# A change to a kernel

A Trainium2 kernel in Tile. Each change is traced through the code before it is run; then its result is given, and at the end why.

## The inputs

From the reference program:

~~~python
kernel_name = 'mk_conv_seq_d2_conv_nchw512_f4ee38'
~~~

The reference program's inputs, by name, type and shape:

~~~text
x: float32 [8, 512, 32, 32]
L0_conv_gn_weight: float32 [512]
L0_conv_gn_bias: float32 [512]
L0_conv_w_qkv: float32 [1536, 512]
L0_conv_b_qkv: float32 [1536]
L0_conv_w_proj: float32 [512, 512]
L0_conv_b_proj: float32 [512]
L1_conv_gamma: float32 [512]
L1_conv_beta: float32 [512]
L1_conv_q_w: float32 [512, 512]
L1_conv_q_b: float32 [512]
L1_conv_k_w: float32 [512, 512]
L1_conv_k_b: float32 [512]
L1_conv_v_w: float32 [512, 512]
L1_conv_v_b: float32 [512]
L1_conv_p_w: float32 [512, 512]
L1_conv_p_b: float32 [512]
~~~

## The kernel

This version passes the check below. Parts that the changes do not touch are left out, as marked.

~~~python
from contextlib import ExitStack
import concourse.bass as bass
import concourse.tile as tile
from concourse import mybir
from concourse.bass import ds, ts
from concourse.masks import make_identity
from concourse._compat import with_exitstack
F32 = mybir.dt.float32
I32 = mybir.dt.int32
AF = mybir.ActivationFunctionType
ALU = mybir.AluOpType
# ... lines 12 to 18 stand in the diff
def two_attention_blocks_kernel(
    ctx: ExitStack,
    tc: tile.TileContext,
    x: bass.AP,
# ... lines 23 to 26 left out
):
    nc = tc.nc
    B, C, T = x.shape
    KC = C // P
    HT = T // 2
    NS = T // P
    const = ctx.enter_context(tc.tile_pool(name="const", bufs=1))
    small = ctx.enter_context(tc.tile_pool(name="small", bufs=3))
    par = const.tile([P, 4 * len(PARAMS)], F32, name="par")
    nc.scalar.dma_start(par, params)
    gm = const.tile([P, 2, P], F32, name="gm")
    nc.scalar.dma_start(gm, gmat.rearrange("l p m -> p l m"))
    ident = const.tile([P, P], F32, name="ident")
    make_identity(nc, ident)
    ones = const.tile([P, P], F32, name="ones")
    nc.vector.memset(ones, 1.0)
# ... lines 43 to 48 left out
    def matmul(*args, **kw):
        tc.keep_in_program_order(nc.tensor.matmul(*args, **kw))
    def transpose(*args):
        tc.keep_in_program_order(nc.tensor.transpose(*args))
    def pcols(name):
        i = 4 * PARAMS.index(name)
        return par[:, i : i + 4]
    def pcol(name, c):
        return pcols(name)[:, c : c + 1]
    ubias = const.tile([P, KC], F32, name="ubias")
    obias = [const.tile([P, KC], F32, name=f"obias{i}") for i in range(2)]
    dram = ctx.enter_context(tc.tile_pool(name="dram", bufs=1, space=bass.MemoryType.DRAM))
    products = {n: dram.tile([C, C], F32, name=f"product_{n}") for n in "mz"}
    weights = {"q": w[0], "k": w[1], "v": w[2], "p": w[3], **products}
    class GroupNorm:
        def __init__(self, layer, uid):
            self.layer, self.uid = layer, uid
            self.mv = small.tile([P, KC, 2], F32, tag="mv", name=f"mv_{uid}")
            self.st = [None] * KC
        def half_stats(self, c, half, xh):
            if self.st[c] is None:
                self.st[c] = small.tile([P, 2, 6], F32, tag="bnst", bufs=4, name=f"bnst_{self.uid}_{c}")
            nc.vector.bn_stats(self.st[c][:, half, :], xh)
        def end_stats(self, c):
            nc.vector.bn_aggr(self.mv[:, c, :], self.st[c])
        def stats(self, c, xt):
            for i in range(2):
                self.half_stats(c, i, xt[:, ts(i, HT)])
# ... lines 77 to 83 stand in the diff
            nc.vector.tensor_sub(d, mean, self.gmean)
            d2 = small.tile([P, KC], F32, tag="d2", name=f"d2_{self.uid}")
            nc.vector.tensor_mul(d2, d, d)
# ... lines 87 to 93 stand in the diff
            nc.gpsimd.tensor_tensor(rstd, ve, mhalf, ALU.pow)
            self.s = small.tile([P, KC], F32, tag="s", name=f"s_{self.uid}")
            nc.vector.tensor_mul(self.s, rstd, pcols(f"gn_w{self.layer}"))
# ... lines 97 to 99 left out
            nc.vector.tensor_sub(self.b, pcols(f"gn_b{self.layer}"), ms)
        def apply(self, engine, dst, src, c):
            s, b = self.s[:, c : c + 1], self.b[:, c : c + 1]
            if engine is nc.scalar:
                nc.scalar.activation(dst, src, AF.Identity, bias=b, scale=s)
            else:
                engine.tensor_scalar(dst, src, s, b, ALU.mult, ALU.add)
    def left_sums(lo, hi, s124, add, sub):
        n = len(lo)
        s1, s2, s4 = ([f(j) for j in range(n)] for f in s124)
        a11, a21, a12, a22 = [l[0] for l in lo], [l[1] for l in lo], [h[0] for h in hi], [h[1] for h in hi]
        steps = [lambda j=j: add(s1[j], a21[j], a22[j]) for j in range(n)]
        steps += [lambda j=j: sub(s2[j], s1[j], a11[j]) for j in range(n)]
        steps += [lambda j=j: sub(a21[j], a11[j], a21[j]) for j in range(n)]
        steps += [lambda j=j: sub(s4[j], a12[j], s2[j]) for j in range(n)]
        return {1: a11, 2: a12, 3: s4, 4: a22, 5: s1, 6: s2, 7: a21}, steps
    def right_sums(lo, hi, t124, sub):
        n = len(lo)
        t1, t2, t4 = ([f(j) for j in range(n)] for f in t124)
        b11, b12, b21, b22 = [l[0] for l in lo], [l[1] for l in lo], [h[0] for h in hi], [h[1] for h in hi]
        steps = []
        for j in range(n):
            steps.append(lambda j=j: sub(t1[j], b12[j], b11[j]))
            steps.append(lambda j=j: sub(t2[j], b22[j], t1[j]))
            steps.append(lambda j=j: sub(b12[j], b22[j], b12[j]))
            steps.append(lambda j=j: sub(t4[j], b21[j], t2[j]))
        return {1: b11, 2: b21, 3: b22, 4: t4, 5: t1, 6: t2, 7: b12}, steps
    def main_path(ctx):
        big = ctx.enter_context(tc.tile_pool(name="big", bufs=NBIG))
        wpool = ctx.enter_context(tc.tile_pool(name="wpool", bufs=3))
        upool = ctx.enter_context(tc.tile_pool(name="upool", bufs=1))
        rpool = ctx.enter_context(tc.tile_pool(name="rpool", bufs=2))
        rowpool = ctx.enter_context(tc.tile_pool(name="rows", bufs=3, space=bass.MemoryType.DRAM))
        spool = ctx.enter_context(tc.tile_pool(name="spill", bufs=2, space=bass.MemoryType.DRAM))
        ps_sc = ctx.enter_context(tc.tile_pool(name="ps_sc", bufs=3, space=bass.MemoryType.PSUM))
        ps_acc = ctx.enter_context(tc.tile_pool(name="ps_acc", bufs=2, space=bass.MemoryType.PSUM))
        def big_tile(name, shape=(P, T)):
            return big.tile(list(shape), F32, tag="big", name=name)
        def pair_tile(name):
            return big_tile(name, (P, 2, HT))
        def acc_tile(name):
            return ps_acc.tile([P, HT], F32, tag="acc", name=name)
        def sc_tile(name):
            return ps_sc.tile([P, 2, HT], F32, tag="sc", name=name)
        def load_x(b, c, what):
            t = big_tile(f"{what}_{b}_{c}")
            nc.sync.dma_start(t, x[b, c * P : (c + 1) * P, :])
            return t
        background = []
# ... lines 149 to 169 stand in the diff
                    elif p == 2:
                        done(i, 0, 0, ps["a"][:, i, :], None)
                    elif p == 6:
                        upper(u2, i, "u")
                    elif p == 7:
                        upper(u3, i, "w")
                        done(i, 1, 1, ps["c"][:, i, :], u3[i])
                    elif p == 4:
# ... lines 178 to 188 stand in the diff
        def prepare(n):
            t = wpool.tile([P, 7, 2, C // 2], F32, tag="w", name=f"prepare_{n}")
            half = lambda kh, mh: weights[n][ts(kh, C // 2), ts(mh, C // 2)].rearrange("(k p) m -> p k m", p=P)
            f = weight_factors(t)
            for p, kh, mh in ((1, 0, 0), (7, 0, 1), (4, 1, 1), (2, 1, 0)):
                nc.sync.dma_start(f[p], half(kh, mh))
            _, steps = left_sums(
# ... lines 196 to 198 left out
            return t, steps
# ... lines 200 to 205 left out
        def load_weight():
            if uses:
                n = uses.pop(0)
                t = wpool.tile([P, 7, 2, C // 2], F32, tag="w", name=f"w_{n}_{len(uses)}")
                nc.sync.dma_start(t, wdram[n])
                loaded.append((n, t))
        def weight(n):
            name, t = loaded.pop(0)
            assert name == n
            return weight_factors(t)
        def image_factors(h, uid):
            tiles = [pair_tile(f"t{i}_{uid}") for i in (1, 2, 4)]
            halves = lambda t: (t[:, :HT], t[:, HT:])
            return right_sums(
                [halves(t) for t in h[:2]], [halves(t) for t in h[2:]],
                [lambda j, t=t: t[:, j, :] for t in tiles], nc.vector.tensor_sub,
            )
# ... lines 223 to 236 stand in the diff
            def done(i, r, c, ps, u):
                dst = out[2 * c + i][:, :, ts(r, C // 2)]
                src = ps.rearrange("p (a b) -> p a b", a=2)
                if u is None:
                    nc.scalar.copy(dst, src)
                else:
                    nc.vector.tensor_add(dst, src, u.rearrange("p (a b) -> p a b", a=2))
            wino(name, mm, done, **kw)
            return out
        def biased(out, bias):
            def done(i, r, c, ps, u):
                oc = 2 * r + i
                dst = out[oc][:, ts(c, HT)]
                if u is None:
                    nc.scalar.activation(dst, ps, AF.Identity, bias=bias[:, oc : oc + 1])
                else:
                    nc.vector.scalar_tensor_tensor(dst, ps, bias[:, oc : oc + 1], u, ALU.add, ALU.add)
            return done
        def channel_tiles(name):
            return [big_tile(f"{name}_{c}") for c in range(KC)]
        def conv(wf, hf, bias, name, **kw):
            out = channel_tiles(name)
# ... lines 259 to 270 stand in the diff
            nc.gpsimd.tensor_tensor(all_recs, all_recs, rc, ALU.add)
            rows = rowpool.tile([2, 4, P], F32, tag="rows", name=f"rows_{uid}")
            nc.sync.dma_start(rows.rearrange("j i n -> i j n"), rc[0:P:32, :, :])
            if across:
                r = pair_tile(f"r_{uid}")
                for j in range(2):
                    row = rows[j : j + 1].rearrange("j i n -> j (i n)")
                    nc.sync.dma_start(r[:, j, :], row.to_broadcast([P, HT]))
            else:
                r = rpool.tile([P, HT], F32, tag="r", name=f"r_{uid}")
                for j in range(2):
                    row = rows[j : j + 1].rearrange("j i n -> j (i n)")
                    nc.sync.dma_start(r[ts(j, 64), :], row.to_broadcast([64, HT]))
# ... lines 284 to 336 stand in the diff
            flat = total.rearrange("p a b -> p (a b)")
            scale = C**-0.5
            tiles = {}
            halves = lambda t: (t[:, :HT], t[:, HT:])
            ef = {p: [] for p in range(1, 8)}
# ... lines 342 to 348 stand in the diff
                    s = 4 * c + 2 * j + i
                    dst = e[s][:, ts(r, HT)]
                    if u is None:
                        nc.scalar.activation(dst, ps, AF.Exp, scale=scale)
                    else:
                        nc.vector.tensor_add(dst, ps, u)
                        nc.scalar.activation(dst, dst, AF.Exp, scale=scale)
                    if (r, c) == (1, 0):
                        if s == 0:
                            background.append(lambda: nc.gpsimd.tensor_copy(flat, e[0]))
                        else:
                            background.append(lambda: nc.vector.tensor_add(flat, flat, e[s]))
                    elif (r, c) == (0, 1):
                        background.append(lambda: nc.vector.tensor_add(flat, flat, e[s]))
                        if i == 1:
                            t = [pair_tile(f"t{n}_{uid}_{j}") for n in (1, 2, 4)]
                            fs, steps = right_sums(
                                [halves(e[2 * j + n]) for n in range(2)], [halves(e[4 + 2 * j + n]) for n in range(2)],
                                [lambda n, t=t: t[:, n, :] for t in t], nc.vector.tensor_sub,
                            )
                            for p in fs:
                                ef[p] += fs[p]
                            background.extend(steps)
                wino(f"sc_{uid}_{j}", mm, done)
            return e, total, ef
# ... lines 374 to 380 stand in the diff
                oc = 2 * row + i
                o = upool.tile([P, HT], F32, tag="o", bufs=2, name=f"o_{uid}_{oc}_{c}")
                if u is None:
                    nc.vector.tensor_mul(o, ps, r[:, c, :])
                else:
                    nc.vector.tensor_add(o, ps, u)
                    nc.vector.tensor_mul(o, o, r[:, c, :])
                xh = xt[oc][:, ts(c, HT)]
                nc.vector.scalar_tensor_tensor(xh, o, obias[1][:, oc : oc + 1], xh, ALU.add, ALU.add)
                nc.sync.dma_start(out[b, oc * P : (oc + 1) * P, ts(c, HT)], xh)
            wino(f"av_{uid}", mm, done, hooks=hooks)
        def raw(n, i):
            ts_ = [pair_tile(f"raw{n}_{h}") for h in range(2)]
            for h in range(2):
                nc.sync.dma_start(ts_[h], w[i, ts(h, C // 2), :].rearrange("(kc p) o -> p kc o", p=P))
            return [ts_[kc // 2][:, kc % 2, :] for kc in range(KC)]
        def natural(wt, nm):
            ts_ = [pair_tile(f"nat{nm}_{h}") for h in range(2)]
            t = [ts_[o // 2][:, o % 2, :] for o in range(KC)]
# ... lines 400 to 406 stand in the diff
                    nc.scalar.copy(t[o], pt)
            return t
        def product(lhs, rhs, nm):
            ts_ = [pair_tile(f"prod{nm}_{h}") for h in range(2)]
# ... lines 411 to 417 stand in the diff
        def bias_product(dst, lhs, vec, add, nm):
# ... lines 419 to 425 stand in the diff
                    nc.vector.tensor_copy(dst[:, oc : oc + 1], ps[:, 0:1])
                else:
                    nc.vector.tensor_add(dst[:, oc : oc + 1], ps[:, 0:1], pcol(add, oc))
        def prologue():
# ... lines 430 to 432 left out
            first = {n: prepare(n) for n in "vqk"}
            wk = natural(raw_k, "k")
            wq = natural(raw_q, "q")
            norm = GroupNorm(0, "0_0")
            for c in range(KC):
                norm.stats(c, h0[c])
            product(wq, wk, "m")
            norm.group_mean(acc_tile("gmean_0_0")[:, :KC])
            bias_product(ubias, wk, "bq1", None, "u")
            norm.affine(acc_tile("gvar_0_0")[:, :KC])
            for c in range(KC):
                norm.apply(nc.scalar if c % 2 else nc.gpsimd, h0[c], h0[c], c)
            raw_v = raw("v", 6)
            raw_p = raw("p", 7)
            hf, steps = image_factors(h0, "h0_0")
            for n in "vqk":
                background.extend(first[n][1][:2])
                if n == "v":
# ... lines 451 to 456 stand in the diff
            x1 = [load_x(1, c, "x1") for c in range(KC)] if B > 1 else []
            norm1 = GroupNorm(0, "0_1")
# ... lines 459 to 464 stand in the diff
            bias_product(obias[1], raw_p, "bv1", "bp1", "o")
            bias_product(obias[0], raw("p0", 3), "bv0", "bp0", "o0")
            later = []
            for n in "pmz":
                t, steps = prepare(n)
                later.append(steps)
                later.append([lambda n=n, t=t: keep(n, t), load_weight])
            return v, q, k, norm1, later
        v, q, k, norm0, later = prologue()
        for b in range(B):
            more = b + 1 < B
            extra = [[] for _ in range(2 * 2 * KC)]
            for i, fs in enumerate(later):
                extra[i] += fs
            later = []
            if more:
                h0 = [load_x(b + 1, c, "h0") for c in range(KC)]
                hf0, steps = image_factors(h0, f"h0_{b + 1}")
                for c in range(KC):
# ... lines 484 to 502 stand in the diff
                run_background(len(background))
            norm1 = GroupNorm(1, f"1_{b}")
            def residual(i, r, c, ps, u):
                oc = 2 * r + i
                xh = xt[oc][:, ts(c, HT)]
                nc.vector.scalar_tensor_tensor(xh, ps, obias[0][:, oc : oc + 1], xh, ALU.add, ALU.add)
                if u is not None:
                    nc.vector.tensor_add(xh, xh, u)
# ... lines 511 to 519 stand in the diff
            affine = lambda: norm1.affine(acc_tile(f"gvar_1_{b}")[:, :KC])
            def normed():
# ... lines 522 to 542 stand in the diff
                [halves(t) for t in g[:2]], [halves(t) for t in g[2:]],
                [lambda j, t=t: t[:, j, :] for t in stiles], nc.vector.tensor_add, nc.vector.tensor_sub,
            )
            background.extend(steps)
            e, total, ef = scores1(b, gf, hf1, f"1_{b}")
            if b + 2 < B:
                norm0 = GroupNorm(0, f"0_{b + 2}")
                for c in range(KC):
                    def ahead(c=c, b=b):
                        norm0.stats(c, load_x(b + 2, c, "ahead"))
                    background.append(ahead)
# ... lines 554 to 561 stand in the diff
            stiles = [big_tile(f"sz{i}_{b}", (P, 2, 2, C // 2)) for i in (1, 2, 4)]
            halves = lambda t: (t[:, :, : C // 2], t[:, :, C // 2 :])
            zf, steps = left_sums(
                [halves(t) for t in z[:2]], [halves(t) for t in z[2:]],
                [lambda j, t=t: t[:, j, :, :] for t in stiles], nc.vector.tensor_add, nc.vector.tensor_sub,
            )
            background.extend(steps)
            hooks = [[] for _ in range(7)]
            if b + 2 < B:
                hooks[0].append(lambda: norm0.affine(acc_tile(f"gvar_0_{b + 2}")[:, :KC]))
            if more:
                q, k, v = ([None] * KC for _ in range(3))
                def fetch(i, c):
                    t = (pair_tile if i == 2 else big_tile)(f"{'qkv'[i]}0_{b + 1}_{c}_again")
                    nc.sync.dma_start(t.rearrange("p a b -> p (a b)") if i == 2 else t, spill[i, c])
# ... lines 577 to 584 stand in the diff
        ):
            extreme = small.tile([P, 1], F32, tag="extreme", name=f"extreme{i}")
            nc.vector.tensor_reduce(extreme, t, AX.XY, op)
            nc.vector.tensor_scalar(good[:, i : i + 1], extreme, limit, None, within)
# ... lines 589 to 595 stand in the diff
        qkpool = ctx.enter_context(tc.tile_pool(name="gqka", bufs=1))
        work = ctx.enter_context(tc.tile_pool(name="gwork", bufs=2))
        ps_sc = ctx.enter_context(tc.tile_pool(name="gps_sc", bufs=2, space=bass.MemoryType.PSUM))
        ps_acc = ctx.enter_context(tc.tile_pool(name="gps_acc", bufs=2, space=bass.MemoryType.PSUM))
        wpool = ctx.enter_context(tc.tile_pool(name="gw", bufs=2))
        def weight(n):
            t = wpool.tile([P, KC, C], F32, tag="w", name=f"g_w_{n}")
            nc.sync.dma_start(t, weights[n].rearrange("(kc p) o -> p kc o", p=P))
            return t
        def acc_tile(name):
            return ps_acc.tile([P, HT], F32, tag="acc", name=name)
        def normed(layer, xt):
            norm = GroupNorm(layer, f"general_{layer}")
            for c in range(KC):
                norm.stats(c, xt[c])
            norm.group_mean(acc_tile(f"g_gmean_{layer}")[:, :KC])
            norm.affine(acc_tile(f"g_gvar_{layer}")[:, :KC])
            h = [imgs.tile([P, T], F32, tag=f"h{c}", name=f"g_h{layer}_{c}") for c in range(KC)]
# ... lines 614 to 616 left out
        def by_channel(wt, h, biases, name):
            t = [qkpool.tile([P, T], F32, tag=f"{name}{oc}", name=f"g_{name}_{oc}") for oc in range(KC)]
            for oc in range(KC):
                for th in range(2):
                    ps = acc_tile(f"g_ps_{name}_{oc}_{th}")
                    for kc in range(KC):
                        nc.tensor.matmul(
                            ps, wt[:, kc, ts(oc, P)], h[kc][:, ts(th, HT)], start=(kc == 0), stop=(kc == KC - 1)
                        )
                    nc.vector.tensor_scalar(t[oc][:, ts(th, HT)], ps, biases[:, oc : oc + 1], None, ALU.add)
            return t
        def by_token(wt, h, name):
            t = qkpool.tile([P, NS, C], F32, tag="v", name=f"g_{name}")
            for s in range(NS):
                ps = acc_tile(f"g_ps_{name}_{s}")
                for kc in range(KC):
                    nc.tensor.matmul(ps, h[kc][:, ts(s, P)], wt[:, kc, :], start=(kc == 0), stop=(kc == KC - 1))
                nc.vector.tensor_copy(t[:, s, :], ps)
            return t
        def softmax_transposed(score, scale, uid):
            sc = ps_sc.tile([P, T], F32, tag="sc", name=f"g_sc_{uid}")
            for sh in range(2):
                score(sc[:, ts(sh, HT)], sh)
            top = work.tile([P, 1], F32, tag="top", name=f"g_top_{uid}")
            nc.vector.tensor_reduce(top, sc, AX.X, ALU.max)
            ntop = work.tile([P, 1], F32, tag="ntop", name=f"g_ntop_{uid}")
            nc.vector.tensor_scalar(ntop, top, -scale, None, ALU.mult)
            e = work.tile([P, T], F32, tag="e", name=f"g_e_{uid}")
            rsum = work.tile([P, 1], F32, tag="rsum", name=f"g_rsum_{uid}")
            nc.scalar.activation(e, sc, AF.Exp, bias=ntop, scale=scale, accum_out=rsum)
# ... lines 647 to 649 left out
            eT = work.tile([P, NS, P], F32, tag="eT", name=f"g_eT_{uid}")
            for g in range(NS // 4):
                pt = acc_tile(f"g_tr_{uid}_{g}")
                for j in range(4):
                    nc.tensor.transpose(pt[:, ts(j, P)], e[:, ts(4 * g + j, P)], ident)
                nc.vector.tensor_copy(eT[:, ts(g, 4), :], pt.rearrange("p (a b) -> p a b", a=4))
# ... lines 656 to 659 left out
        h = normed(0, xt)
        q = by_channel(weight("q"), h, pcols("bq0"), "q")
        k = by_channel(weight("k"), h, pcols("bk0"), "k")
        v = by_token(weight("v"), h, "v0")
        a = [qkpool.tile([P, T], F32, tag=f"a{c}", name=f"g_a_{c}") for c in range(KC)]
        for hp in range(KC):
            for t in range(NS):
                ps = acc_tile(f"g_av0_{hp}_{t}")
                for j in range(2):
                    rows = slice(j * 64, (j + 1) * 64)
                    def score(dst, sh, rows=rows):
                        nc.tensor.matmul(dst, q[hp][rows, ts(t, P)], k[hp][rows, ts(sh, HT)], start=True, stop=True)
                    eT = softmax_transposed(score, (C // 8) ** -0.5, f"0_{hp}_{t}_{j}")
                    for s in range(NS):
                        nc.tensor.matmul(
                            ps[rows, :P], v[:, s, hp * P + j * 64 : hp * P + (j + 1) * 64], eT[:, s, :],
                            start=(s == 0), stop=(s == NS - 1),
                        )
                nc.vector.tensor_copy(a[hp][:, ts(t, P)], ps[:, :P])
        wp = weight("p")
        for oc in range(KC):
            for th in range(2):
                ps = acc_tile(f"g_ps_p_{oc}_{th}")
                for kc in range(KC):
                    nc.tensor.matmul(
                        ps, wp[:, kc, ts(oc, P)], a[kc][:, ts(th, HT)], start=(kc == 0), stop=(kc == KC - 1)
                    )
                xh = xt[oc][:, ts(th, HT)]
                nc.vector.scalar_tensor_tensor(xh, ps, obias[0][:, oc : oc + 1], xh, ALU.add, ALU.add)
        h = normed(1, xt)
        g = by_channel(weight("m"), h, ubias, "q")
        z = by_token(weight("z"), h, "z1")
        for t in range(NS):
            def score(dst, sh):
                for kc in range(KC):
                    nc.tensor.matmul(
                        dst, g[kc][:, ts(t, P)], h[kc][:, ts(sh, HT)], start=(kc == 0), stop=(kc == KC - 1)
                    )
            eT = softmax_transposed(score, C**-0.5, f"1_{t}")
            for c in range(KC):
                ps = acc_tile(f"g_av1_{t}_{c}")
                for s in range(NS):
                    nc.tensor.matmul(
                        ps[:, :P], z[:, s, ts(c, P)], eT[:, s, :], start=(s == 0), stop=(s == NS - 1)
                    )
                xq = xt[c][:, ts(t, P)]
                nc.vector.scalar_tensor_tensor(xq, ps[:, :P], obias[1][:, c : c + 1], xq, ALU.add, ALU.add)
# ... lines 707 to 715 left out
def kernel(**inputs):
# ... lines 717 to 720 left out
    B, C, H, W = x.shape
    NH, KC = 8, C // P
    w0 = np.asarray(inputs["L0_conv_w_qkv"]).reshape(NH, 3, C // NH, C).transpose(1, 3, 0, 2).reshape(3, C, C)
    b0 = np.asarray(inputs["L0_conv_b_qkv"]).reshape(NH, 3, C // NH).transpose(1, 0, 2).reshape(3, C)
# ... lines 725 to 733 left out
    for i, n in enumerate((C // 32, C // 8)):
        for g in range(P // n):
            gmat[i, g * n : (g + 1) * n, g * n : (g + 1) * n] = 1.0 / n
    arrays = {
        "in_x": np.ascontiguousarray(x.reshape(B, C, H * W)),
# ... lines 739 to 743 left out
    args = [nc.dram_tensor(n, a.shape, mybir.dt.from_np(a.dtype), kind="ExternalInput").ap() for n, a in arrays.items()]
    args.append(nc.dram_tensor("out", (B, C, H * W), F32, kind="ExternalOutput").ap())
# ... lines 746 to 748 left out
    return np.asarray(r.results[0]["out"]).reshape(B, C, H, W)
~~~

## The check

Each version is built for the chip and then run in the instruction-level simulator with its race detector on. The run must end, and the outputs must be finite and agree with the reference within bounds. A version can fail by a data race, a semaphore race, a deadlock, NaN or inf, wrong values, a read of memory that it has not written, or a refusal by the build. The simulator fills memory that was never written with NaN and refuses most reads of bytes that still belong to an earlier tile. Tile gives a tile its slot at its first write; tiles of one tag take their slots in the order in which the code first writes them, while other ready work may be reordered; a deadlock over slots is found when the kernel is built.

## Change 1, to the kernel above

~~~diff
--- before.py
+++ after.py
@@ -12,7 +12,7 @@
 AX = mybir.AxisListType
 P = 128
 EPS = 1e-5
-NBIG = 33
+NBIG = 32
 RECIPROCALS_MIN, RECIPROCALS_MAX = 1e-20, 1e20
 PARAMS = ["gn_w0", "gn_b0", "bq0", "bk0", "bv0", "bp0", "gn_w1", "gn_b1", "bq1", "bk1", "bv1", "bp1"]
 @with_exitstack
@@ -77,7 +77,7 @@
             self.end_stats(c)
         def group_mean(self, ps):
             mean, var = self.mv[:, :, 0], self.mv[:, :, 1]
-            nc.tensor.matmul(ps, gm[:, self.layer, :], mean, start=True, stop=True)
+            matmul(ps, gm[:, self.layer, :], mean, start=True, stop=True)
             self.gmean = small.tile([P, KC], F32, tag="gmean", name=f"gmean_{self.uid}")
             nc.vector.tensor_copy(self.gmean, ps)
             d = small.tile([P, KC], F32, tag="d", name=f"d_{self.uid}")
@@ -87,7 +87,7 @@
             self.dv = small.tile([P, KC], F32, tag="dv", name=f"dv_{self.uid}")
             nc.vector.tensor_add(self.dv, d2, var)
         def affine(self, ps):
-            nc.tensor.matmul(ps, gm[:, self.layer, :], self.dv, start=True, stop=True)
+            matmul(ps, gm[:, self.layer, :], self.dv, start=True, stop=True)
             ve = small.tile([P, KC], F32, tag="ve", name=f"ve_{self.uid}")
             nc.vector.tensor_scalar(ve, ps, EPS, None, ALU.add)
             rstd = small.tile([P, KC], F32, tag="rstd", name=f"rstd_{self.uid}")
@@ -149,21 +149,25 @@
         def run_background(n):
             for _ in range(min(n, len(background))):
                 background.pop(0)()
-        def wino(uid, mm, done, order=(1, 2, 6, 5, 7, 4, 3), hooks=(), back=2):
+        tail = []
+        def finish():
+            while tail:
+                tail.pop(0)()
+        def wino(uid, mm, done, hooks=(), after=(), back=2):
             hooks = list(hooks)
             ps, t1, u2, u3 = {}, {}, {}, {}
             bank = {1: "a", 2: "a", 6: "b", 7: "b", 4: "b", 5: "c", 3: "c"}
-            ran = set()
             def u_tile(what, i):
-                return upool.tile([P, HT], F32, tag=f"{what}{i}", name=f"{what}{i}_{uid}")
+                return upool.tile([P, HT], F32, tag=f"{what}{i}", bufs=2 if what == "t" else 1, name=f"{what}{i}_{uid}")
             def upper(t, i, what):
                 t[i] = u_tile(what, i)
                 nc.vector.tensor_add(t[i], ps["b"][:, i, :], t1[i])
-            for p in order:
-                if bank[p] not in ps:
+            def step(p):
+                start = bank[p] not in ps
+                if start:
                     ps[bank[p]] = sc_tile(f"ps{bank[p]}_{uid}")
                 for i in range(2):
-                    mm(p, i, ps[bank[p]][:, i, :], bank[p] not in ran)
+                    mm(p, i, ps[bank[p]][:, i, :], start)
                     if p == 1:
                         t1[i] = u_tile("t", i)
                         nc.scalar.copy(t1[i], ps["a"][:, i, :])
@@ -178,11 +182,14 @@
                         done(i, 1, 0, ps["b"][:, i, :], t1[i])
                     elif p == 3:
                         done(i, 0, 1, ps["c"][:, i, :], u2[i])
-                ran.add(bank[p])
                 run_background(back)
-                if hooks:
-                    for f in hooks.pop(0):
-                        f()
+                for f in hooks.pop(0) if hooks else ():
+                    f()
+            step(1)
+            finish()
+            for p in (6, 2, 5, 7):
+                step(p)
+            tail.extend([lambda: step(4), lambda: step(3), *after])
         wdram = {n: dram.tile([P, 7, 2, C // 2], F32, name=f"sums_{n}") for n in weights}
         def weight_factors(t):
             return {p: t[:, p - 1, :, :] for p in range(1, 8)}
@@ -223,14 +230,14 @@
         def by_channel(wf, hf, uid, done, **kw):
             def mm(p, i, ps, start):
                 for k in range(2):
-                    nc.tensor.matmul(ps, wf[p][:, k, ts(i, P)], hf[p][k], start=start and k == 0, stop=k == 1, skip_group_check=True)
+                    matmul(ps, wf[p][:, k, ts(i, P)], hf[p][k], start=start and k == 0, stop=k == 1, skip_group_check=True)
             wino(uid, mm, done, **kw)
         def by_token(wf, hf, name, **kw):
             out = [big_tile(f"{name}_{j}", (P, 2, C)) for j in range(NS // 2)]
             def mm(p, i, ps, start):
                 for jj in range(2):
                     for k in range(2):
-                        nc.tensor.matmul(
+                        matmul(
                             ps[:, ts(jj, C // 2)], hf[p][k][:, ts(2 * i + jj, P)], wf[p][:, k, :],
                             start=start and (jj, k) == (0, 0), stop=(jj, k) == (1, 1), skip_group_check=True,
                         )
@@ -259,12 +266,9 @@
             by_channel(wf, hf, name, biased(out, bias), **kw)
             return out
         def reciprocals(total, uid, across):
-            if across:
-                sums = acc_tile(f"sums_{uid}")[:, : 2 * P].rearrange("p (a b) -> p a b", a=2)
-            else:
-                sums = sc_tile(f"sums_{uid}")[:, 0, : 2 * P].rearrange("p (a b) -> p a b", a=2)
+            sums = acc_tile(f"sums_{uid}")[:, : 2 * P].rearrange("p (a b) -> p a b", a=2)
             for i in range(4):
-                nc.tensor.matmul(sums[ts(i, 32), :, :], ones[:, :32], total[:, :, ts(i, P)], start=True, stop=True)
+                matmul(sums[ts(i, 32), :, :], ones[:, :32], total[:, :, ts(i, P)], start=True, stop=True)
             rc = rpool.tile([P, 2, P], F32, tag="rc", name=f"rc_{uid}")
             nc.vector.reciprocal(rc, sums)
             nc.vector.tensor_tensor(low_recs, low_recs, rc, ALU.min)
@@ -284,53 +288,44 @@
             return r
         def attention0(b, q, k, v, extra):
             a = channel_tiles(f"a0_{b}")
-            ending = []
-            NB = 4
+            scaled = None
             for hp in range(KC):
                 for tb in range(2):
                     uid = f"0_{b}_{hp}_{tb}"
                     total = pair_tile(f"sum_{uid}")
+                    es = []
+                    for s in range(NS):
+                        sc = sc_tile(f"sc_{uid}_{s}")
+                        for j in range(2):
+                            matmul(
+                                sc[:, j, :], k[hp][ts(j, 64), ts(s, P)], q[hp][ts(j, 64), ts(tb, HT)],
+                                start=True, stop=True,
+                            )
+                        e = pair_tile(f"e_{uid}_{s}")
+                        nc.scalar.activation(e, sc, AF.Exp, scale=(C // 8) ** -0.5)
+                        if s == 1:
+                            nc.vector.tensor_add(total, es[0], e)
+                        elif s > 1:
+                            nc.vector.tensor_add(total, total, e)
+                        es.append(e)
+                    for f in extra.pop(0) if extra else ():
+                        f()
+                    if scaled:
+                        scaled()
                     av = acc_tile(f"av_{uid}")
-                    prev = None
-                    for part in range(NS // NB):
-                        es = []
-                        for s in range(part * NB, (part + 1) * NB):
-                            sc = sc_tile(f"sc_{uid}_{s}")
-                            for j in range(2):
-                                nc.tensor.matmul(
-                                    sc[:, j, :],
-                                    k[hp][j * 64 : (j + 1) * 64, ts(s, P)],
-                                    q[hp][j * 64 : (j + 1) * 64, ts(tb, HT)],
-                                    start=True, stop=True,
-                                )
-                            e = pair_tile(f"e_{uid}_{s}")
-                            nc.scalar.activation(e, sc, AF.Exp, scale=(C // 8) ** -0.5)
-                            if s == 1:
-                                nc.vector.tensor_add(total, prev, e)
-                            elif s > 1:
-                                nc.vector.tensor_add(total, total, e)
-                            prev = e
-                            es.append(e)
-                        if ending:
-                            ending.pop(0)()
-                        for f in extra.pop(0) if extra else ():
-                            f()
-                        for s in range(part * NB, (part + 1) * NB):
-                            for j in range(2):
-                                nc.tensor.matmul(
-                                    av[j * 64 : (j + 1) * 64, :],
-                                    v[s // 2][:, s % 2, hp * P + j * 64 : hp * P + (j + 1) * 64],
-                                    es[s - part * NB][:, j, :],
-                                    start=(s == 0), stop=(s == NS - 1),
-                                )
-                    r = {}
-                    def sums(uid=uid, total=total, r=r):
-                        r[0] = reciprocals(total, uid, False)
+                    for s in range(NS):
+                        for j in range(2):
+                            matmul(
+                                av[ts(j, 64), :], v[s // 2][:, s % 2, hp * P + j * 64 : hp * P + (j + 1) * 64],
+                                es[s][:, j, :], start=(s == 0), stop=(s == NS - 1),
+                            )
+                    for f in extra.pop(0) if extra else ():
+                        f()
+                    r = reciprocals(total, uid, False)
                     def scaled(hp=hp, tb=tb, av=av, r=r):
-                        nc.vector.tensor_mul(a[hp][:, ts(tb, HT)], av, r[0])
-                    ending += [sums, scaled]
+                        nc.vector.tensor_mul(a[hp][:, ts(tb, HT)], av, r)
             assert not extra
-            return a, ending
+            return a, scaled
         def scores1(b, gf, hf, uid):
             e = [big_tile(f"e_{uid}_{s}") for s in range(NS)]
             total = pair_tile(f"sum_{uid}")
@@ -342,7 +337,7 @@
             for j in range(2):
                 def mm(p, i, ps, start):
                     for k in range(2):
-                        nc.tensor.matmul(
+                        matmul(
                             ps, hf[p][k][:, ts(2 * j + i, P)], gf[p][k], start=start and k == 0, stop=k == 1, skip_group_check=True
                         )
                 def done(i, r, c, ps, u):
@@ -374,7 +369,7 @@
         def values1(b, zf, ef, r, xt, uid, hooks):
             def mm(p, i, ps, start):
                 for k in range(4):
-                    nc.tensor.matmul(
+                    matmul(
                         ps, zf[p][k // 2][:, k % 2, ts(i, P)], ef[p][k], start=start and k == 0, stop=k == 3, skip_group_check=True
                     )
             def done(i, row, c, ps, u):
@@ -400,7 +395,7 @@
             for o in range(KC):
                 pt = acc_tile(f"tr_w{nm}_{o}")
                 for kc in range(KC):
-                    nc.tensor.transpose(pt[:, ts(kc, P)], wt[kc][:, ts(o, P)], ident)
+                    transpose(pt[:, ts(kc, P)], wt[kc][:, ts(o, P)], ident)
                 if o % 2 == 0:
                     nc.vector.tensor_copy(t[o], pt)
                 else:
@@ -411,7 +406,7 @@
             for ic in range(KC):
                 ps = acc_tile(f"ps_w{nm}_{ic}")
                 for kc in range(KC):
-                    nc.tensor.matmul(ps, lhs[kc][:, ts(ic, P)], rhs[kc], start=(kc == 0), stop=(kc == KC - 1))
+                    matmul(ps, lhs[kc][:, ts(ic, P)], rhs[kc], start=(kc == 0), stop=(kc == KC - 1))
                 nc.scalar.copy(ts_[ic // 2][:, ic % 2, :], ps)
             for h in range(2):
                 nc.sync.dma_start(products[nm][ts(h, C // 2), :].rearrange("(kc p) o -> p kc o", p=P), ts_[h])
@@ -419,7 +414,7 @@
             for oc in range(KC):
                 ps = acc_tile(f"ps_b{nm}_{oc}")
                 for kc in range(KC):
-                    nc.tensor.matmul(
+                    matmul(
                         ps[:, 0:1], lhs[kc][:, ts(oc, P)], pcol(vec, kc), start=(kc == 0), stop=(kc == KC - 1)
                     )
                 if add is None:
@@ -451,6 +446,7 @@
                     background.extend(steps)
                 background.extend(first[n][1][2:])
             v = by_token(weight_factors(first["v"][0]), hf, "v0_0", back=6)
+            finish()
             run_background(len(background))
             for n in "vqk":
                 keep(n, first[n][0])
@@ -459,6 +455,7 @@
             background.extend(lambda c=c: norm1.stats(c, x1[c]) for c in range(len(x1)))
             q = conv(weight_factors(first["q"][0]), hf, pcols("bq0"), "q0_0")
             k = conv(weight_factors(first["k"][0]), hf, pcols("bk0"), "k0_0")
+            finish()
             norm1.group_mean(acc_tile("gmean_0_1")[:, :KC])
             product(natural(raw_v, "v"), raw_p, "z")
             norm1.affine(acc_tile("gvar_0_1")[:, :KC])
@@ -484,19 +481,19 @@
                     extra[2 + c].append(lambda c=c: norm0.apply(nc.scalar, h0[c], h0[c], c))
                 for i, f in enumerate(steps):
                     extra[8 + i].append(f)
-            a, ending = attention0(b, q, k, v, extra)
+            a, scaled = attention0(b, q, k, v, extra)
             xt = [load_x(b, c, "x") for c in range(KC)]
             af, steps = image_factors(a, f"a_{b}")
-            ends = [[ending[0]], [ending[1], lambda: background.extend(steps)]]
+            ends = [[], [scaled, lambda: background.extend(steps)]]
             spill = None
             if more:
                 spill = spool.tile([3, KC, P, T], F32, tag="spill", name=f"spill_{b}")
                 def store(i, tiles):
                     for c in range(KC):
                         nc.sync.dma_start(spill[i, c], tiles[c].rearrange("p a b -> p (a b)") if i == 2 else tiles[c])
-                vn = by_token(weight("v"), hf0, f"v0_{b + 1}", hooks=ends)
-                load_weight()
-                store(2, vn)
+                vn = by_token(
+                    weight("v"), hf0, f"v0_{b + 1}", hooks=ends, after=[load_weight, lambda: store(2, vn)]
+                )
             else:
                 for f in sum(ends, []):
                     f()
@@ -511,9 +508,7 @@
                 background.append(lambda: norm1.half_stats(oc, c, xh))
                 if c == 1 - r:
                     background.append(lambda: norm1.end_stats(oc))
-            by_channel(weight("p"), af, f"p_{b}", residual)
-            load_weight()
-            run_background(len(background))
+            by_channel(weight("p"), af, f"p_{b}", residual, after=[load_weight])
             h1 = channel_tiles(f"h1_{b}")
             hf1, steps1 = image_factors(h1, f"h1_{b}")
             mean = lambda: norm1.group_mean(acc_tile(f"gmean_1_{b}")[:, :KC])
@@ -522,21 +517,25 @@
                 for c in range(KC):
                     norm1.apply((nc.scalar, nc.gpsimd)[c % 2] if more else (nc.scalar, nc.vector)[c % 2], h1[c], xt[c], c)
             if more:
-                qn = conv(weight("q"), hf0, pcols("bq0"), f"q0_{b + 1}", hooks=[[mean], [], [affine], [normed]])
-                load_weight()
-                store(0, qn)
-                background.extend(steps1)
-                kn = conv(weight("k"), hf0, pcols("bk0"), f"k0_{b + 1}")
-                load_weight()
-                store(1, kn)
+                all_background = lambda: run_background(len(background))
+                hooks = [[], [all_background], [mean], [affine], [normed, lambda: background.extend(steps1)]]
+                qn = conv(
+                    weight("q"), hf0, pcols("bq0"), f"q0_{b + 1}", hooks=hooks,
+                    after=[load_weight, lambda: store(0, qn)],
+                )
+                kn = conv(
+                    weight("k"), hf0, pcols("bk0"), f"k0_{b + 1}", after=[load_weight, lambda: store(1, kn)]
+                )
+                run_background(len(background))
             else:
+                finish()
+                run_background(len(background))
                 mean()
                 affine()
                 normed()
                 background.extend(steps1)
-            run_background(len(background))
-            g = conv(weight("m"), hf1, ubias, f"g1_{b}")
-            load_weight()
+                run_background(len(background))
+            g = conv(weight("m"), hf1, ubias, f"g1_{b}", after=[load_weight])
             stiles = [pair_tile(f"sg{i}_{b}") for i in (1, 2, 4)]
             halves = lambda t: (t[:, :HT], t[:, HT:])
             gf, steps = left_sums(
@@ -554,8 +553,7 @@
             state = {}
             def sums():
                 state["r"] = reciprocals(total, f"1_{b}", True)
-            z = by_token(weight("z"), hf1, f"z1_{b}", hooks=[[], [], [], [], [sums]], back=3)
-            load_weight()
+            z = by_token(weight("z"), hf1, f"z1_{b}", hooks=[[], [], [], [], [sums]], back=3, after=[load_weight])
             run_background(len(background))
             if b + 2 < B:
                 norm0.group_mean(acc_tile(f"gmean_0_{b + 2}")[:, :KC])
@@ -577,8 +575,9 @@
                     (q, k, v)[i][c] = t
                 order = [(0, 0), (1, 0)] + [(2, c) for c in range(KC)] + [(i, c) for c in range(1, KC) for i in range(2)]
                 for n, (i, c) in enumerate(order):
-                    hooks[2 + n // 3].append(lambda i=i, c=c: fetch(i, c))
+                    hooks[(2, 4, 5, 6)[n // 3]].append(lambda i=i, c=c: fetch(i, c))
             values1(b, zf, ef, state["r"], xt, f"1_{b}", hooks)
+            finish()
         good = small.tile([P, 2], F32, tag="good", name="good")
         for i, (t, op, limit, within) in enumerate(
             ((low_recs, ALU.min, RECIPROCALS_MIN, ALU.is_ge), (all_recs, ALU.add, RECIPROCALS_MAX, ALU.is_le))
@@ -589,7 +588,7 @@
         both = small.tile([P, 1], F32, tag="both", name="both")
         nc.vector.tensor_mul(both, good[:, 0:1], good[:, 1:2])
         ps = acc_tile("ps_good")
-        nc.tensor.matmul(ps[0:1, 0:1], both, ones[:, 0:1], start=True, stop=True)
+        matmul(ps[0:1, 0:1], both, ones[:, 0:1], start=True, stop=True)
         nc.vector.tensor_scalar(flag, ps[0:1, 0:1], -1.0, float(P), ALU.mult, ALU.add)
     def general_path(b, ctx):
         imgs = ctx.enter_context(tc.tile_pool(name="gimg", bufs=1))
~~~

### Trace

1. Hunks, in order.
- `NBIG` goes 33 to 32: one slot fewer under tag "big" ([P, 1024] F32, 4 KiB a partition).
- `group_mean` and `affine` go through the `matmul` wrapper, as do all later main-path matmuls and transposes. The wrapper adds program order.
- `wino`: the order becomes 1, 6, 2, 5, 7. Steps 4 and 3, with `after`, are put in `tail` and run by `finish()` in the next `wino`, after its `step(1)`. Tag "t0"/"t1" gets `bufs=2`.
- `reciprocals`: always an "acc" PSUM tile.
- `attention0`: eight `e` tiles a block, `av` afterwards, one `scaled` left over.
- The prologue gets two `finish()` calls; the main loop moves `load_weight` and `store` into `after`.
- g and z get `after=[load_weight]`; `values1` fetches at hooks 2, 4, 5, 6, then `finish()`.
- `ps_good` is wrapped.

2. Space. With C = 512, T = 1024 taken from x's shape, "big" loses 4 KiB. "t0" and "t1" each gain one [P, 512] F32 buffer, 2 KiB apiece. The sum is unchanged. PSUM pools keep 3 sc tiles of two banks and 2 acc tiles of one bank, eight banks together.

3. PSUM accumulation under the new order. Is `start` still set only on the first matmul in a bank? `start = bank[p] not in ps` is taken before the tile is made. Bank "a" starts at p=1 and p=2 adds; "b" starts at p=6, then 7 and 4 add; "c" starts at 5 and 3 adds. For i=0 and i=1 the outputs are separate 2 KiB banks of the sc tile. The PSUM page of the Trainium skill says a first-matmul flag clears bits over the whole bank, so p=2 must not set it; it does not. Closed by that `start` line.

4. Are t1, u2, u3 right under 1, 6, 2, 5, 7? `upper(u2, ...)` at p=6 needs t1 from p=1. p=7 reads "b" (6+7) and t1, then `done(i, 1, 1, ps["c"]...)` reads "c" holding p=5. p=4 then gives `done(i, 1, 0, ...)`, and p=3 gives `done(i, 0, 1, ..., u2[i])`. All are prior in the sequence. t1 is live across the next `step(1)`, which writes a new t; two buffers cover that. The old sc tiles b and c stay while the new a takes the third slot; the old "a" ended at p=2. No cycle there.

5. attention0 slots, block 7 of b=0: v 4, q[3] and k[3] 2, a 4, h0 4, its three t tiles, eight e, one total: 26 of 32. Earlier blocks hold more q and k but fewer a and t. The e tiles of a block are freed by its `av` matmuls, which stand before the next block's score matmuls. `extra` has 16 lists, and 8 blocks pop two each, so `assert not extra` holds.

6. What else now waits in the tail? After wino returns, the blocks (r,c) = (1,0) and (0,1) of its output are unwritten until the next `finish()`. Every reader in between must avoid them.
- Prologue v: `finish()` directly follows. q's tail runs in k; k's tail at `finish()`.
- vn: `store(2, vn)` is itself in `after`, and the name is bound by then.
- p: residual puts `half_stats` in background as it writes. In q, `step(1)` pops only appended entries, then `finish()` runs, and `all_background` is at hook 1, `mean` at hook 2. Covered.
- qn, kn: stores in `after`. kn's tail runs in g. g reads hf1, from h1, which `normed` wrote at q's hook 4.

7. g is next. `g = conv(..., after=[load_weight])` returns with steps 4 and 3 pending. For `biased`, `oc = 2 * r + i` and `dst = out[oc][:, ts(c, HT)]`. So (0,1), from p=3, is g[0][:, 512:1024] and g[1][:, 512:1024]; (1,0), from p=4, is g[2], g[3] in columns 0:512. Then `gf, steps = left_sums(` over `halves(t) for t in g[:2]` and g[2:], then `background.extend(steps)`, then `scores1`. No `finish()` stands between in the printed lines.

8. Do those steps touch the unwritten parts before `finish()`? Background before: `run_background(len(background))` empties it before g, and g's `done` appends nothing, so the left sums are at its head. In scores1, j=0, `wino` runs `step(1)`. Its matmuls read gf[1] = a11 = g[0], g[1] columns 0:512, which is (0,0), written at p=2: fine. Then, still in `step(1)`, `run_background(back)` with back=2 pops two entries. The list starts `add(s1[j], a21[j], a22[j])` for j = 0, 1.
- a21 = `l[1] for l in lo` = g[0], g[1] columns 512:1024, the (0,1) block of p=3.
- a22 = g[2], g[3] columns 512:1024, the (1,1) block, written at p=7.
Only then comes `finish()`, whose second entry is `step(3)`, the first writer of a21's bytes. So `nc.vector.tensor_add` of s1[0] and s1[1] is issued before any write of g[0][:, 512:1024].

9. Can scheduling save it? Dependencies follow program order of accesses: the read precedes the write, so the only edge is write-after-read. The tail's write is held behind the read. The g[0] slot exists, from the p=2 copy of its first half, so the read is of a placed tile whose second half still holds whatever was there. "big" slots have been cycled many times by b=0 (raw weights, natural tiles, e tiles), so those bytes belong to an earlier tile. This occurs on every schedule.

10. The same at z. `by_token` writes `out[2 * c + i][:, :, ts(r, C // 2)]`; (1,0) from p=4 is z[0], z[1] in the second half, which is a21 there. `background.extend(steps)` precedes `values1`, whose `step(1)` pops s1 first. A second instance, later.

11. Remaining places. The total of scores1: by z's hook 4 the pops are 3 in step 1, 4 in the old tail and 12 in the four steps after it, 19 against at most 16 entries, so the sums are complete. `values1` fetches: three at hook 2 against s2 and two t2 tiles freed after p=6; three at hook 4 against six more freed by p=7; the rest follow p=4 and p=3. No slot cycle was found.

12. Weighing. The left sums of g read a half of g before its tail step has written it, in the first batch and on every schedule. The simulator refuses bytes of an earlier tile; wrong values would only follow if that guard were absent. A slot deadlock at build stays a small alternative, since some lines are left out. The forecast is a refused read of unwritten data.

Verdict before the run: it reads memory that it has not written, or goes out of bounds (chance of passing: 4 in 100).

### Result

The version read memory that it had not written, or went out of bounds.

~~~text
RuntimeError: Attempt to read data for sbuf tensor t2_h0_0_301 (id: 53) accessed memory that's uninitialized
~~~

## Trying a fix

The message names t2_h0_0, made by image_factors in the prologue. hf[6] is its two halves. In by_token("v0_0", back=6) the background likely starts with two weight sums (some prepare lines are left out), then t1[0], t2[0], b12[0], t4[0], t1[1], t2[1]. Six pops after step(1) stop short of t2[1], the eighth, and p=6 reads it. The old order popped twelve before p=6; moving 6 ahead of 2 halved that. back=12 restores the count. The same kind of early read stands where g and z are summed: step(1) pops both s1 sums before finish() writes a21. There the sums must enter after the old tail, and four must run before p=6 needs s2; appending both to tail keeps the overlap.

~~~diff
--- before.py
+++ after.py
@@ -446,5 +446,5 @@
                     background.extend(steps)
                 background.extend(first[n][1][2:])
-            v = by_token(weight_factors(first["v"][0]), hf, "v0_0", back=6)
+            v = by_token(weight_factors(first["v"][0]), hf, "v0_0", back=12)
             finish()
             run_background(len(background))
@@ -543,5 +543,5 @@
                 [lambda j, t=t: t[:, j, :] for t in stiles], nc.vector.tensor_add, nc.vector.tensor_sub,
             )
-            background.extend(steps)
+            tail.extend([lambda: background.extend(steps), lambda: run_background(4)])
             e, total, ef = scores1(b, gf, hf1, f"1_{b}")
             if b + 2 < B:
@@ -564,5 +564,5 @@
                 [lambda j, t=t: t[:, j, :, :] for t in stiles], nc.vector.tensor_add, nc.vector.tensor_sub,
             )
-            background.extend(steps)
+            tail.extend([lambda: background.extend(steps), lambda: run_background(4)])
             hooks = [[] for _ in range(7)]
             if b + 2 < B:
~~~

Twelve pops write both halves of t2 before p=6. For g and z, finish() now writes the last two blocks, queues eight sums and runs s1 and s2 before p=6; p=2 and p=7 find a12 and a21 ready. No tile is added, and the sz tiles are first written after the z tail, which eases the 32 slots. The totals are still complete by hook 4. A slot deadlock or a fault in left-out lines remains the main risk. Chance of passing: 83 in 100.

The patched version read memory that it had not written, or went out of bounds.

~~~text
RuntimeError: Attempt to read data for sbuf tensor sum_1_0_1777 (id: 303) accessed memory that's potentially conflicting with
  - h0_1_1_689 (line 137, id: 113)
~~~

### A second try, on top of the first

The first fault is gone: the run is past the prologue and fails at sum_1_0, the total of scores1 for b=0, whose slot earlier held h0_1_1. That total gets its first write from the copy of e[0], queued by done only for s == 0. Here mm and done are defined in the loop over j and look j up when called. Change 1 put steps 4 and 3 of the first wino into tail, which runs inside the second wino, when j is already 1. So (r,c)=(1,0) gives s = 4*0 + 2*1 + i, that is 2 and 3, never 0: no copy runs, and an add reads flat unwritten. The matmuls use the wrong 2*j + i too. Both functions must keep their own j. The other printed deferred closures read names not rebound before their tail runs.

~~~diff
--- before.py
+++ after.py
@@ -336,10 +336,10 @@
             ef = {p: [] for p in range(1, 8)}
             for j in range(2):
-                def mm(p, i, ps, start):
+                def mm(p, i, ps, start, j=j):
                     for k in range(2):
                         matmul(
                             ps, hf[p][k][:, ts(2 * j + i, P)], gf[p][k], start=start and k == 0, stop=k == 1, skip_group_check=True
                         )
-                def done(i, r, c, ps, u):
+                def done(i, r, c, ps, u, j=j):
                     s = 4 * c + 2 * j + i
                     dst = e[s][:, ts(r, HT)]
~~~

With j bound at definition, the tail of the first wino yields s = 0, 1, 4 and 5, so the copy comes first and every half of e[0] to e[7] is written once. Each tile is added to the total before its right sums change it, and all eight are in by hook 4 of z. No space changes. What remains is a slot cycle or a fault late in values1, where fetches and sz tiles meet a nearly full pool. Chance of passing: 84 in 100.

The patched version passed the check.

The run confirms that the three repairs together pass; no chip ran them, and no hunk was tested alone, so the early sums of g and z rest on the code. The patch cures the faults. `back=12` pops more than the eight entries that reach t2[1]. The nature of the first two entries was guessed, but `background.extend(first[n][1][:2])` puts two ahead of the image sums whatever they are. "Written once" is false: `nc.scalar.activation(dst, dst, AF.Exp, scale=scale)` rewrites a block.

## Why change 1 failed

Two rules decide. The first comes from the code and the message: a read issued before its writer is not ordered behind it, so a queued sum must be popped before the product that uses it and after the step that writes what it reads. In the prologue, product 2 stood between products 1 and 6 and gave its own six pops. For g and z, the whole `wino` had ended before the sums were queued.

The second is Python's: a function defined in a loop looks up the loop's variable when it is called. Before the change, all seven products of a `wino` ran inside the iteration of `scores1` that defined `mm` and `done`, so `j` was still right. Work put in `tail` outlives that iteration, and `j=j` keeps its value.

By the code a chip would be harmed too (not run): v would be built from stale bytes, and in `scores1` the deferred blocks of the first half would be computed and stored under the second half's numbers.

The trace in hindsight. The outcome was reached by a wrong cause. Steps 7 to 9 followed g's left sums, but the run stopped in the prologue. Step 12's "The left sums of g read a half of g before its tail step has written it, in the first batch" describes a fault in the code, not the one met first. Step 6 closed the prologue with "`finish()` directly follows", which is true but checks only the tail, not the background entries that product 6 needs.

Step 6 also checked a name looked up by a deferred function only for `vn`, and not for the `mm` and `done` of each `wino`, so `scores1` was missed. Step 11's "so the sums are complete" counted entries to be run, but with `j` already 1 the one that first writes the total is never queued. Its pop count of 19 holds, as does step 5's count of 26 slots.

The g and z faults stand in the code; no run met them, since both were mended in the first try. The failing run's message shows that the build ended, and a slot deadlock is found at the build, so step 12's doubt about one is settled: there was none. The patched version passed as well.

To carry over. When a change reorders steps that are interleaved with a queue of deferred writes, count for each step how many queue entries have run before it, check that every queued write of its operands is among them, and check that no entry runs before the step that writes what the entry reads. When it defers a function, check also that each name the function looks up has the value meant for it when it runs.
